# A change to a kernel

A Trainium2 kernel in raw Bass. Each change is traced through the code before it is run; then its result is given, and at the end why.

## The inputs

From the reference program:

~~~python
kernel_name = 'mk_gnn_ffn_d1_gnn_r8_6ed4af'
~~~

The reference program's inputs, by name, type and shape:

~~~text
x: float32 [6250, 256]
src: int32 [206250]
dst: int32 [206250]
L0_gnn_W: float32 [256, 256]
L0_gnn_a_src: float32 [8, 32]
L0_gnn_a_dst: float32 [8, 32]
L0_gnn_gamma: float32 [256]
L0_gnn_beta: float32 [256]
L0_ffn_gate_w: float32 [256, 16]
L0_ffn_gate_b: float32 [16]
L0_ffn_w1: float32 [16, 256, 512]
L0_ffn_b1: float32 [16, 512]
L0_ffn_w2: float32 [16, 512, 256]
L0_ffn_b2: float32 [16, 256]
L0_ffn_gamma: float32 [256]
L0_ffn_beta: float32 [256]
~~~

## The kernel

This version passes the check below. Parts that the changes do not touch are left out, as marked.

~~~python
from contextlib import ExitStack
import concourse.bass as bass
import numpy as np
from concourse import mybir
F32 = mybir.dt.float32
BF16 = mybir.dt.bfloat16
I32 = mybir.dt.int32
I16 = mybir.dt.int16
U32 = mybir.dt.uint32
ALU = mybir.AluOpType
ACT = mybir.ActivationFunctionType
AX = mybir.AxisListType
P = 128
N, D = 6250, 256
# ... lines 15 to 22 left out
YROW = D + 2
GRP = 7
NGRP = TILES // GRP
# ... lines 26 to 47 left out
SEGS = 2 * TILES + 1
# ... lines 49 to 51 left out
EXPERTS, FF = 16, 512
KD, KF = D // P, FF // P
# ... lines 54 to 57 left out
FFN_BODY = 4
FFN_LAG = 3
FFN_AHEAD = 3
FFN_SPARE = FFN_LAG + FFN_BODY + FFN_AHEAD
DROWS = PADFFN + FFN_SPARE * P
FFN_LIST = 128
LIST_AT = 4 * EXPERTS
DUMP = 2 * TILES * P
FFN_TILES = MAXFFN + FFN_LAG + FFN_BODY
MINFFN = 2 * N // P
WLOADS = ((0, 2), (2, 4), (4, 8), (8, 12), (12, 16))
# ... lines 69 to 86 left out
def build(nc, x, src, dst, W, a_src, a_dst, gamma, beta, gate_w, gate_b, w1, b1, w2, b2, fgamma, fbeta, out, stage=9):
    ctx = ExitStack()
    with ctx:
# ... lines 90 to 99 left out
        y_rows = nc.dram_tensor("y_rows", [(TILES + 1) * P, YROW], F32).ap()
# ... lines 101 to 103 left out
        ident = sb("ident", [P, P])
        zeroed = sem("zeroed")
        norms = Norms(sem)
        w_in = [sem(f"w_in{q}") for q in range(len(WLOADS))]
# ... lines 108 to 114 left out
        nmr = nsb("nmr", [P, TILES])
# ... lines 116 to 119 left out
        finish = Finish(nc, nodes, turn_taken, x_all, ident, rstd, nmr, gates, gw, gb, y_rows, listing)
        with ExitStack() as graph:
            acc = graph.enter_context(nc.sbuf_tensor("acc", [P, TILES, SUM], F32))
            finish.acc = acc
            with ExitStack() as first_tile, ExitStack() as edge:
# ... lines 125 to 133 left out
                with ExitStack() as lists:
# ... lines 135 to 144 left out
                    turn = lsb("turn", [P, SEGS + 1])
                    stage1(nc, x, src, dst, W, a_src, a_dst, table, src_pad, dst_pad, dst_half, x_all, acc, ident,
                           node_iota, node_id, neg_first, mean_var, rstd, nmr, norms, raw_sc, lo_f, lo_i,
                           chunk_range, unsorted, y_rows, listing, zeroed, finish, step_no, ones, turn)
                    opening = Opening(nc, first_tile, src_pad, dst_pad, dst_half, table, ident, lo_i, neg_main)
                    stage2(nc, opening, node_id, step_no, ones, turn, ident, table, schedule, zeroed, raw_sc, dst_tab, lo_f, chunk_range, unsorted, neg_first,
                           neg_main, counts, seg_max, finish, gamma, beta, gate_w, gate_b)
                    with nc.cleanup_on_exit():
                        bounds(nc, opening, table, schedule, src_pad, dst_pad, ident, node_iota, neg_first, dst_tab, dst_split,
                               counts, seg_max)
                        overflow(nc, opening, table, schedule, src_pad, dst_pad, acc, ident, node_iota, neg_first, dst_tab, counts)
                stage3(nc, opening, table, src_pad, dst_pad, dst_half, finish, node_iota, node_id, neg_main, dst_split, lo_i)
        w1_sb = right("w1_sb", [P, EXPERTS, KD, FF])
        w2_sb = right("w2_sb", [P, EXPERTS, KF, D])
        b1T = right("b1T", [P, EXPERTS, KF])
        put_all, get_all = right("put_all", [P, FFN_LIST], dt=I32), right("get_all", [P, FFN_LIST], dt=I32)
        expert_l, passes_i = right("expert_l", [1, FFN_LIST + 4], dt=I32), right("passes_i", [P, 2], dt=I32)
        second = right("second", [P, FFN_LIST])
        get_at, xt = right("get_at", [P, FFN_BODY], dt=I32), right("xt", [P, FFN_BODY, YROW])
        x_in = [sem(f"x5_in{i}") for i in range(FFN_BODY)]
        last_tiles(nc, finish, finish.base, listing, y_rows, w1, w2, b1, w1_sb, w2_sb, b1T, w_in, put_all, get_all,
                   expert_l, passes_i, second, get_at, xt, x_in, right, listers)
# ... lines 167 to 170 left out
        stage6(nc, b1T, b2, w1, w2, w1_sb, w2_sb, w_in, y_rows, chosen, ident, put_all, get_all, second, expert_l, passes_i, get_at, xt, x_in,
# ... lines 172 to 174 left out
def stage1(nc, x, src, dst, W, a_src, a_dst, table, src_pad, dst_pad, dst_half, x_all, acc, ident, node_iota, node_id,
           neg_first, mean_var, rstd, nmr, norms, raw_sc, lo_f, lo_i, chunk_range, unsorted, y_rows,
           listing, zeroed, finish, step_no, ones_2, turn):
    with ExitStack() as ctx:
# ... lines 179 to 215 left out
        xn = sb("xn", [P, GRP, D])
        xnT = sb("xnT", [P, GRP, D])
        rows = sb("rows", [P, GRP, D])
        ps_t = [pb(f"ps_t{i}", [P, 512]) for i in range(2)]
        ps_h = [pb(f"ps_h{i}", [P, 512]) for i in range(4)]
        x_in = [sem(f"x_in{i}") for i in range(NGRP)]
        w_in = sem("w_in")
# ... lines 223 to 251 left out
        def _(sp):
            def x_rows(g):
                t0 = g * GRP
                nt = GRP if g < NGRP - 1 else GRP - 1
                sp.dma_start(x_all[:, t0:t0 + nt, :],
                             x[t0 * P:(t0 + nt) * P, :].rearrange("(t p) d -> p t d", p=P)).then_inc(x_in[g], 16)
# ... lines 258 to 275 left out
            for g in range(2, NGRP):
                x_rows(g)
            sp.dma_start(x_all[0:LAST, FULL, :], x[FULL * P:N, :]).then_inc(x_in[NGRP - 1], 16)
            for it in range(1):
                for k in range(GRP):
                    sp.wait_ge(rows_ready, k + 1)
                    sp.dma_start(table[k * P:(k + 1) * P, 0:D], rows[:, k, :]).then_inc(rows_out[k], 16)
            with sp.Fori(1, NGRP) as it:
                for k in range(GRP):
                    sp.wait_ge(rows_ready, it * GRP + (k + 1))
                    sp.dma_start(table[bass.ds(it * (GRP * P) + k * P, P), 0:D], rows[:, k, :]).then_inc(rows_out[k], 16)
            sp.wait_ge(acc_zero, 1)
            sp.dma_start(y_rows[TILES * P:(TILES + 1) * P, :], acc[:, 0, 0:YROW]).then_inc(zeroed, 16)
            sp.dma_start(listing.rearrange("(p c) -> p c", p=P),
                         acc[:, :, :].rearrange("p t s -> p (t s)")[:, 0:DROWS // P]).then_inc(zeroed, 16)
            for k in range(GRP):
                sp.wait_ge(rows_out[k], 16 * NGRP)
            sp.wait_ge(edges_out, 48)
        @block.gpsimd
        def _(pool):
            pool.memset(ident[:, :], 0.0).then_inc(consts, 1)
            pool.memset(a_blk[:, :, :], 0.0).then_inc(consts, 1)
            pool.wait_ge(consts, 2)
            pool.affine_select(out=ident[:, :], in_=ident[:, :], compare_op=ALU.not_equal, fill=1.0, base=0,
# ... lines 300 to 317 left out
            pool.memset(turn[:, :], 1.0).then_inc(consts, 1)
            pool.wait_ge(consts, 13)
            pool.memset(turn[:, 0:1], 0.0).then_inc(consts, 1)
            pool.memset(turn[:, TILES:TILES + 1], -float(FULL)).then_inc(consts, 1)
            pool.memset(turn[:, TILES + 1:TILES + 2], 0.0).then_inc(consts, 1)
            pool.memset(turn[:, SEGS:SEGS + 1], 0.0).then_inc(consts, 1)
# ... lines 324 to 335 left out
        def _(act):
            act.dma_start(w_ext[:, :, 0:D], W.rearrange("(a p) n -> p a n", p=P)).then_inc(w_in, 16)
            act.dma_start(a_col[:, 0, :], a_src.rearrange("(a h) d -> (h d) a", a=2)).then_inc(w_in, 16)
            act.dma_start(a_col[:, 1, :], a_dst.rearrange("(a h) d -> (h d) a", a=2)).then_inc(w_in, 16)
            def root(g):
                act.wait_ge(norms.var_ready, g + 1)
                act.activation(rstd[:, g * GRP:(g + 1) * GRP], nmr[:, g * GRP:(g + 1) * GRP], ACT.Sqrt).then_inc(norms.std_ready, 1)
            def norm(g, k):
# ... lines 344 to 348 left out
                act.activation(xn[:, k, :], x_all[:, t, :], ACT.Identity,
                               bias=nmr[:, t:t + 1], scale=rstd[:, t:t + 1]).then_inc(xn_ready, 1)
            def turned(g, k):
# ... lines 352 to 355 left out
                act.activation(xnT[:, k, :], ps_t[t % 2][:, 0:D], ACT.Copy).then_inc(xnT_ready, 1)
            act.preload_act_table(ACT.Sqrt)
            for a in range(2):
                act.wait_ge(w_tr, a + 1)
                act.activation(w_T[:, a, :], ps_t[a][:, 0:D], ACT.Copy).then_inc(w_tr_copied, 1)
# ... lines 361 to 365 left out
            for g in range(NGRP):
                for k in range(GRP):
                    if k < GRP - 1:
                        norm(g, k + 1)
                    elif g < NGRP - 1:
                        norm(g + 1, 0)
                    turned(g, k)
                    if k == 2 and g < NGRP - 1:
# ... lines 374 to 376 left out
        def _(dve):
# ... lines 378 to 382 left out
            def feature_stats(g):
                dve.wait_ge(x_in[g], 16 if g < NGRP - 1 else 32)
                group_stats(dve, link, lambda k: x_all[:, g * GRP + k, :], stats, mv, spare, mean_var, g)
                dve.tensor_scalar(nmr[:, g * GRP:(g + 1) * GRP], mean_var[:, g * GRP:(g + 1) * GRP, 1], EPS, None,
                                  ALU.add).then_inc(norms.var_ready, 1)
            def feature_scale(g):
# ... lines 389 to 391 left out
                dve.scalar_tensor_tensor(nmr[:, at], mean_var[:, at, 0], -1.0, rstd[:, at], ALU.mult,
                                         ALU.mult).then_inc(norms.scale_ready, 1)
            def score_columns():
                dve.wait_ge(w_in, 48)
# ... lines 396 to 439 left out
            def first_edges():
# ... lines 441 to 446 left out
                for c in range(2):
                    dve.tensor_scalar(part_diag[0:TILES, c, :], ident[0:TILES, 0:TILES], parts[0:TILES, c:c + 1], None,
# ... lines 449 to 456 left out
            def projected(g, ks):
                for k in ks:
# ... lines 459 to 462 left out
                    dve.tensor_copy(rows[:, k, :], ps_h[k % 4][:, 0:D]).then_inc(rows_ready, 1)
# ... lines 464 to 502 left out
        def _(pe):
            pe.wait_ge(consts, 3)
            pe.wait_ge(w_in, 48)
            for j in range(2):
                for k in range(2):
                    last = pe.transpose(ps_t[j][:, k * P:(k + 1) * P], w_ext[:, k, j * P:(j + 1) * P], ident[:, :])
# ... lines 509 to 517 left out
            def turn(g, k):
                t = g * GRP + k
                pe.wait_ge(xn_ready, t + 1)
                if t >= 2:
                    pe.wait_ge(xnT_ready, t - 1)
                for a in range(2):
                    last = pe.transpose(ps_t[t % 2][:, a * P:(a + 1) * P], xn[:, k, a * P:(a + 1) * P], ident[:, :])
                last.then_inc(xn_tr, 1)
# ... lines 526 to 550 left out
            turn(0, 0)
            for g in range(NGRP):
                for k in range(GRP):
                    if k < GRP - 1:
                        turn(g, k + 1)
                    elif g < NGRP - 1:
                        turn(g + 1, 0)
# ... lines 558 to 561 left out
def stage2(nc, opening, node_id, step_no, ones, turn, ident, table, schedule, zeroed, raw_sc, dst_tab, lo_f, chunk_range, unsorted, neg_first, neg_main, counts,
           seg_max, finish, gamma, beta, gate_w, gate_b):
    with ExitStack() as ctx:
# ... lines 565 to 569 left out
        S = SEGS
        B = SEGS + 1
# ... lines 572 to 612 left out
        def _(act):
            opening.cast(act)
            opening.sources(act, ps_edges)
            act.wait_ge(main_ready, 1)
            opening.relative(act, ps_edges)
            opening.rows(act)
        @block.tensor
        def _(pe):
            pe.wait_ge(best_ready, 1)
            pe.transpose(ps_best[0:2 * HEADS, 0:P], best[:, :, :].rearrange("p a h -> p (a h)"), ident[:, :]).then_inc(best_turned, 1)
# ... lines 623 to 626 left out
        def _(dve):
# ... lines 628 to 633 left out
            dve.tensor_scalar(best_diag[:, :], ident[0:2 * HEADS, 0:2 * HEADS], best_col[:, 0:1], None, ALU.mult).then_inc(best_ready, 1)
# ... lines 635 to 665 left out
            link(dve.tensor_scalar(steps_i[:, :], steps_i[:, :], P.bit_length() - 1, None, ALU.arith_shift_right))
# ... lines 667 to 684 left out
            dve.tensor_scalar(counts[:, 0:1], counts[:, 0:1], QUAD.bit_length() - 1, None, ALU.arith_shift_right).then_inc(counts_ready, 1)
            dve.tensor_scalar(counts[:, 2:3], counts[:, 2:3], QUAD.bit_length() - 1, None, ALU.arith_shift_right).then_inc(counts_ready, 1)
            dve.tensor_scalar(counts[:, 1:2], counts[:, 1:2], 10, None, ALU.arith_shift_right).then_inc(counts_ready, 1)
# ... lines 688 to 691 left out
            def steps(v):
                return v.unsqueeze(2).to_broadcast([P, K, B])
            with dve.Fori(0, blocks) as b:
                link.loop(b, 0, 10)
                link(dve.tensor_tensor(ge[:, :, :], steps(step_no[:, :]), segments(first[:, :]), ALU.is_ge))
# ... lines 697 to 700 left out
                link(dve.tensor_tensor(at[:, :, :], ge[:, :, :], segments(turn[:, :]), ALU.mult))
# ... lines 702 to 723 left out
class Opening:
    def __init__(self, nc, ctx, src_pad, dst_pad, dst_half, table, ident, lo_i, neg_main):
# ... lines 726 to 729 left out
        self.src_pad, self.dst_pad, self.table, self.ident = src_pad, dst_pad, table, ident
# ... lines 731 to 747 left out
    def rows(self, act):
        act.wait_ge(self.row_in, 16)
        act.activation(self.hotT[:, :], self.dst_row[:, :], ACT.Abs, bias=self.neg_id[:, 0:1]).then_inc(self.apart_ready, 1)
        act.wait_ge(self.apart_ready, 1)
        act.activation(self.hotT[:, :], self.hotT[:, :], ACT.Relu, bias=1.0, scale=-1.0).then_inc(self.hotT_ready, 1)
# ... lines 753 to 755 left out
    def edges_up(self, pe, bank):
        pe.wait_ge(self.cast_ready, 1)
        pe.transpose(bank[:, D:D + 2 * WCH], self.edges_f[:, :], self.ident[0:2 * WCH, 0:2 * WCH]).then_inc(self.turned_up, 1)
    def sources(self, act, bank):
        act.wait_ge(self.turned_up, 1)
        for g in range(NG):
            act.activation(self.idx[g][:, :], bank[:, D + GSTART[g]:D + GSTART[g] + GROUPS[g]], ACT.Copy).then_inc(self.idx_ready, 1)
    def relative(self, act, bank):
        act.activation(self.rel[:, :], bank[:, D + WCH:D + 2 * WCH], ACT.Identity,
                       bias=self.neg_main[:, 0:1]).then_inc(self.rel_ready, 1)
    def gathers(self, pool, g):
        pool.wait_ge(self.idx_ready, g + 1)
        for k in range(GROUPS[g]):
            pool.indirect_dma_start(self.gat[:, GSTART[g] + k, :], None, self.table,
                                    bass.IndirectOffsetOnAxis(ap=self.idx[g][:, k:k + 1], axis=0)).then_inc(self.landed[g], 16)
class Steps:
    def __init__(self, nc, ctx, name, schedule, src_pad, dst_pad):
# ... lines 773 to 780 left out
        self.done, self.sp_turn = sem("step_done"), sem("sp_turn")
# ... lines 782 to 785 left out
    def fetch(self, sp, q):
        sp.dma_start(self.row[:, :], self.schedule[bass.ds(q >> ((ROWSTEPS // QUAD).bit_length() - 1), 1), :]).then_inc(self.row_in, 16)
        sp.wait_ge(self.row_in, q * 16 + 16)
        sp.sem_inc(self.sp_turn, 1)
        for k in range(QUAD):
            pos = sp.value_load(self.row[0:1, bass.ds(self.place(q, k), 1)], min_val=0, max_val=E)
            for to, of in ((self.src_i, self.src_pad), (self.dst_i, self.dst_pad)):
                sp.dma_start(to[:, k:k + 1], of[bass.ds(pos, P)].rearrange("(p e) -> p e", e=1)).then_inc(self.edges_in, 16)
        sp.wait_ge(self.done, q * QUAD + QUAD)
        sp.sem_inc(self.sp_turn, 1)
def bounds(nc, opening, table, schedule, src_pad, dst_pad, ident, node_iota, neg_first, dst_tab, dst_split, counts, seg_max):
    with ExitStack() as ctx:
# ... lines 798 to 830 left out
        def _(sp):
            steps = step_count(sp)
            with sp.If(steps > 0):
                with sp.Fori(0, steps) as it:
                    each.fetch(sp, it)
                sp.sem_inc(each.sp_turn, 1)
        @block.gpsimd
        def _(pool):
            opening.gathers(pool, 1)
            steps = step_count(pool)
            with pool.If(steps > 0):
                with pool.Fori(0, steps) as it:
                    pool.wait_ge(each.edges_in, it * (32 * QUAD) + 32 * QUAD)
                    pool.sem_inc(pool_turn, 1)
                    for k in range(QUAD):
                        pool.indirect_dma_start(gat[:, k, :], None, table,
                                                bass.IndirectOffsetOnAxis(ap=each.src_i[:, k:k + 1], axis=0)).then_inc(landed[k], 16)
        @block.tensor
        def _(pe):
            steps = step_count(pe)
            with pe.If(steps > 0):
                pe.wait_ge(ones_ready, 1)
                with pe.Fori(0, steps) as it:
                    for k in range(QUAD):
                        n = it * QUAD + k + 1
                        pe.wait_ge(hot_ready, n)
                        pe.transpose(ps_hot[:, 0:P], hot[:, :], ident[:, :]).then_inc(hot_tr, 1)
# ... lines 858 to 864 left out
        def _(dve):
            link = Chain(dve, dve_chain)
            dve.memset(ones[:, :], 1.0).then_inc(ones_ready, 1)
            steps = step_count(dve)
            with dve.If(steps > 0):
                def heads(v):
                    return v.unsqueeze(1).to_broadcast([P, HEADS // 2, P])
                def step(it, k):
# ... lines 873 to 881 left out
                    dve.tensor_tensor(diag[:, :, :], ident[:, :].unsqueeze(1).to_broadcast([P, HEADS, P]),
# ... lines 883 to 893 left out
                with dve.Fori(0, steps) as it:
# ... lines 895 to 910 left out
def overflow(nc, opening, table, schedule, src_pad, dst_pad, acc, ident, node_iota, neg_first, dst_tab, counts):
    with ExitStack() as ctx:
# ... lines 913 to 945 left out
        def _(sp):
            with sp.Fori(0, step_count(sp)) as it:
                each.fetch(sp, it)
        @block.gpsimd
        def _(pool):
            opening.gathers(pool, 2)
            with pool.Fori(0, step_count(pool)) as it:
                pool.wait_ge(each.edges_in, it * (32 * QUAD) + 32 * QUAD)
                pool.sem_inc(pool_turn, 1)
                for k in range(QUAD):
                    pool.indirect_dma_start(gat[:, k, :], None, table,
                                            bass.IndirectOffsetOnAxis(ap=each.src_i[:, k:k + 1], axis=0)).then_inc(landed[k], 16)
# ... lines 958 to 966 left out
        def _(pe):
            def step(it, k):
# ... lines 969 to 971 left out
                pe.transpose(ps_hot[:, 0:P], hot[:, :], ident[:, :]).then_inc(hot_tr, 1)
# ... lines 973 to 1008 left out
def stage3(nc, opening, table, src_pad, dst_pad, dst_half, finish, node_iota, node_id, neg_main, dst_split, lo_i):
    with ExitStack() as ctx:
# ... lines 1011 to 1024 left out
        ps_t = pb("ps_t_f", [P, 512])
# ... lines 1026 to 1035 left out
        pool_turn = sp_turn = finish.turn_taken
# ... lines 1037 to 1046 left out
        def over_tiles(eng, body, link=None):
# ... lines 1048 to 1057 left out
        def _(sp):
            def window(t):
                return sp.value_load(lo_i[0:1, bass.ds(t, 1)], min_val=0, max_val=E)
            def edges(t):
                lo = window(t)
                sp.wait_ge(cast_ready, t)
                sp.sem_inc(sp_turn, 1)
# ... lines 1065 to 1067 left out
            def tile(t, head, old, last=False):
                if not head:
                    lo = window(t)
                    sp.wait_ge(hotT_ready, t)
                    sp.sem_inc(sp_turn, 1)
# ... lines 1073 to 1075 left out
                if old >= 3:
                    finish.record(sp, t - 3, sp_turn)
            over_tiles(sp, tile)
        @block.gpsimd
        def _(pool):
            def tile(t, head, old, last=False):
# ... lines 1082 to 1084 left out
                for g in range(NG):
# ... lines 1086 to 1089 left out
                    for k in range(groups[g]):
# ... lines 1091 to 1093 left out
                        pool.indirect_dma_start(gat[:, GSTART[g] + k, :], None, table,
                                                bass.IndirectOffsetOnAxis(ap=idx[g][:, k:k + 1], axis=0)).then_inc(landed[g], 16)
            over_tiles(pool, tile)
        @block.scalar
        def _(act):
            act.preload_act_table(ACT.Exp)
            def rows(t):
                act.wait_ge(row_in, t * 16 + 16)
                act.wait_ge(look_done, t * NG)
                act.activation(hotT[:, :], dst_row[:, :], ACT.Abs, bias=neg_id[:, bass.ds(t, 1)]).then_inc(apart_ready, 1)
                act.wait_ge(apart_ready, t + 1)
                act.activation(hotT[:, :], hotT[:, :], ACT.Relu, bias=1.0, scale=-1.0).then_inc(hotT_ready, 1)
# ... lines 1106 to 1109 left out
            def sources(t, g):
                act.wait_ge(turned_up, t + 1)
                act.wait_ge(landed[g], t * (16 * GROUPS[g]))
                act.activation(idx[g][:, :], ps_t[:, D + GSTART[g]:D + GSTART[g] + GROUPS[g]], ACT.Copy).then_inc(idx_ready, 1)
            def relative(t):
                act.wait_ge(hot_ready, t * NG)
                act.activation(rel[:, :], ps_t[:, D + WCH:D + 2 * WCH], ACT.Identity,
                               bias=neg_main[:, bass.ds(t, 1)]).then_inc(rel_ready, 1)
            def tile(t, head, old, last=False):
# ... lines 1119 to 1125 left out
                for g in range(NG):
# ... lines 1127 to 1130 left out
                    if g == 1 and old >= 2:
                        finish.norm_outer(act, t - 2)
                        finish.turned(act, t - 2, ps_t)
# ... lines 1134 to 1138 left out
                    if g == NG - 1 and not last:
                        rows(t + 1)
# ... lines 1141 to 1145 left out
                    if not last:
                        sources(t + 1, g)
# ... lines 1148 to 1153 left out
        def _(pe):
            by_chunk = hotT[:, :].rearrange("n (j p) -> n j p", p=P)
            def edges_up(t):
                pe.wait_ge(cast_ready, t + 1)
                pe.wait_ge(rel_ready, t)
                pe.transpose(ps_t[:, D:D + 2 * WCH], edges_f[:, :],
                             finish.ident[0:2 * WCH, 0:2 * WCH]).then_inc(turned_up, 1)
# ... lines 1161 to 1183 left out
            def tile(t, head, old, last=False):
                if not last:
                    edges_up(t + 1)
                for g in range(NG):
# ... lines 1188 to 1194 left out
                    if g == 0 and old >= 2:
                        finish.turn(pe, t - 2, ps_t)
# ... lines 1197 to 1261 left out
        last = dve.bn_stats(stats[:, k, :], source(k))
# ... lines 1263 to 1265 left out
        last = dve.bn_aggr(mv[:, k, :], stats[:, k, :])
# ... lines 1267 to 1272 left out
class Finish:
    def __init__(self, nc, ctx, turn_taken, x_all, ident, rstd, nmr, gates, gw, gb, y_rows, lists):
# ... lines 1275 to 1278 left out
        self.x_all, self.acc, self.ident, self.rstd, self.nmr = x_all, None, ident, rstd, nmr
        self.gates, self.gw, self.gb, self.y_rows, self.lists = gates, gw, gb, y_rows, lists
        self.gam_sb, self.bet_sb = sb("gam", [P, D]), sb("bet", [P, D])
        self.xn, self.num, self.z, self.low = sb("xn_f", [P, D]), sb("num", [P, SUM]), sb("z", [P, D]), sb("low", [P, D])
# ... lines 1283 to 1290 left out
        self.ones_sq, self.before = sb("ones_sq", [P, P], BF16), sb("before", [P, P], BF16)
# ... lines 1292 to 1314 left out
        self.sent, self.listed = sem("sent"), sem("listed")
# ... lines 1316 to 1348 left out
    def x(self, a):
        return one(self.x_all[:, bass.ds(a, 1), :])
# ... lines 1351 to 1353 left out
    def average(self, dve, link, a):
# ... lines 1355 to 1361 left out
        link(dve.tensor_tensor(num, num, self.xn[:, :], ALU.add))
# ... lines 1363 to 1386 left out
    def scale_outer(self, dve, link, a):
        dve.wait_ge(self.std2_ready, a + 1)
        link(dve.reciprocal(self.rstd[:, bass.ds(a, 1)], self.std2[:, :]))
        dve.scalar_tensor_tensor(self.nmr[:, bass.ds(a, 1)], self.mv2[:, 0:1], -1.0, self.rstd[:, bass.ds(a, 1)],
                                 ALU.mult, ALU.mult).then_inc(self.scale2_ready, 1)
    def choose(self, dve, link, a, ps_route, c=0):
# ... lines 1393 to 1405 left out
    def place(self, dve, link, a, ps_route, iota):
# ... lines 1407 to 1419 left out
        if not (isinstance(a, int) and a == 0):
# ... lines 1421 to 1447 left out
    def scatter(self, pool, a, n):
        m = LAST if a == FULL else P
        pool.wait_ge(self.spots_ready, n + 1)
        for c in range(2):
            pool.indirect_dma_start(self.lists.rearrange("(r e) -> r e", e=1),
                                    bass.IndirectOffsetOnAxis(ap=self.at_i[0:m, n, c:c + 1], axis=0),
# ... lines 1454 to 1457 left out
    def norm_inner(self, act, a):
        if not (isinstance(a, int) and a == 0):
            act.wait_ge(self.var1_ready, a)
        act.activation(self.xn[:, :], self.x(a), ACT.Identity, bias=self.nmr[:, bass.ds(a, 1)],
                       scale=self.rstd[:, bass.ds(a, 1)]).then_inc(self.xn_ready, 1)
    def root_inner(self, act, a):
        act.wait_ge(self.var1_ready, a + 1)
        act.activation(self.std1[:, :], self.var1[:, :], ACT.Sqrt).then_inc(self.std1_ready, 1)
    def root_outer(self, act, a):
        act.wait_ge(self.var2_ready, a + 1)
        act.activation(self.std2[:, :], self.var2[:, :], ACT.Sqrt).then_inc(self.std2_ready, 1)
    def centre(self, act, a):
        act.wait_ge(self.scale1_ready, a + 1)
        act.activation(self.z[:, :], self.num[:, 0:D], ACT.Identity, bias=self.nmr1[:, :],
                       scale=self.rstd1[:, :]).then_inc(self.z_ready, 1)
# ... lines 1473 to 1483 stand in the diff
        act.activation(self.yT[:, :], ps_t[:, 0:D], ACT.Copy).then_inc(self.yT_ready, 1)
# ... lines 1485 to 1494 stand in the diff
        if shared and not (isinstance(a, int) and a == 0):
            pe.wait_ge(self.list_ready, a)
        for d in range(KD):
            pe.matmul(ps_route[:, 0:EXPERTS], self.yT[:, d * P:(d + 1) * P], self.gw[:, d, :], start=(d == 0), stop=False)
        pe.matmul(ps_route[:, 0:EXPERTS], self.ones_row[:, :], self.gb[:, :], start=False, stop=True).then_inc(self.logits_done, 1)
    def ranks(self, pe, a, ps_route):
        pe.wait_ge(self.both_ready, a + 1)
        pe.matmul(ps_route[:, EXPERTS:2 * EXPERTS], self.before[:, :], self.both_h[:, :], start=True, stop=True)
        pe.matmul(ps_route[:, 2 * EXPERTS:3 * EXPERTS], self.ones_sq[:, :], self.both_h[:, :],
                  start=True, stop=True).then_inc(self.ranks_done, 1)
    def fill(self, pe, a, ps_route):
        pe.wait_ge(self.entries, a * 2 + 2)
        for c in range(2):
# ... lines 1508 to 1517 stand in the diff
        self.keep(sp, a, turn)
        sp.wait_ge(self.list_ready, a + 1)
        sp.sem_inc(turn, 1)
        self.keep_gates(sp, a)
        for e in range(EXPERTS):
            at = sp.value_load(self.base_i[0:1, e:e + 1], min_val=0, max_val=DROWS - P)
            sp.dma_start(self.lists[bass.ds(at, P)].unsqueeze(0), self.list_f[e:e + 1, :]).then_inc(self.listed, 16)
def load_weights(eng, q, w1, w2, w1_sb, w2_sb, w_in):
    e = slice(*WLOADS[q])
    eng.dma_start(w1_sb[:, e, :, :].rearrange("p e a f -> p (e a) f"),
                  w1[e, :, :].rearrange("e (a p) f -> p (e a) f", p=P)).then_inc(w_in[q], 16)
    eng.dma_start(w2_sb[:, e, :, :].rearrange("p e a f -> p (e a) f"),
                  w2[e, :, :].rearrange("e (a p) f -> p (e a) f", p=P)).then_inc(w_in[q], 16)
def last_tiles(nc, finish, base, lists, y_rows, w1, w2, b1, w1_sb, w2_sb, b1T, w_in, put_all, get_all,
               expert_l, passes_i, second, get_at, xt, x_in, right, listers):
    with ExitStack() as ctx:
# ... lines 1534 to 1541 left out
        ident = finish.ident
        tile_of, region = right("tile_of", [P, 1], listers), right("region", [P, X1], listers)
        lane, spare_id = right("lane5", [P, P], listers), right("spare_id", [P, P], listers)
        ps_t = pb("ps_t_l", [P, 512])
# ... lines 1546 to 1556 left out
        owner = sb("owner5", [P, 1])
        mine = sb("mine5", [P, X1])
        part = sb("part5", [P, 2, X1])
        found = sb("found5", [P, 2])
        row_f = sb("row_f5", [P, 1])
        row_i = sb("row_i5", [P, 1], I32)
        held = sb("held5", [P, 1])
        ids_f = sb("ids_f", [P, P])
        here = sb("here5", [P, P])
        passes_f = sb("passes_f", [P, 1])
        b1_in = sem("b1_in")
        consts, dve_chain = sem("consts5"), sem("dve_chain_l")
        steps, turned, ids_in = sem("steps5"), sem("turned5"), sem("ids_in")
        sp_turn = pool_turn = finish.turn_taken
        block = ctx.enter_context(nc.Block(no_gpsimd_drain=True))
        a, b = FULL - 1, FULL
# ... lines 1573 to 1584 stand in the diff
                finish.keep_gates(sp, t)
        @block.gpsimd
        def _(pool):
            pool.iota(tile_of[:, :], pattern=[[0, 1]], base=0, channel_multiplier=1,
                      allow_small_or_imprecise_dtypes=True).then_inc(consts, 1)
            pool.iota(region[:, :], pattern=[[CAP, X1]], base=0, channel_multiplier=0,
                      allow_small_or_imprecise_dtypes=True).then_inc(consts, 1)
            pool.iota(lane[:, :], pattern=[[1, P]], base=0, channel_multiplier=0,
                      allow_small_or_imprecise_dtypes=True).then_inc(consts, 1)
            pool.iota(spare_id[:, :], pattern=[[2, P]], base=DUMP, channel_multiplier=0,
                      allow_small_or_imprecise_dtypes=True).then_inc(consts, 1)
            pool.wait_ge(finish.listed, 16 * EXPERTS * (a - 1))
            for n in range(3):
                finish.scatter(pool, a - 1 + n, n)
            pool.wait_ge(steps, 1)
            pool.wait_ge(finish.put, 96)
            pool.sem_inc(pool_turn, 1)
            pool.indirect_dma_start(ids_f[:, :], None, lists.rearrange("(r e) -> r e", e=P),
                                    bass.IndirectOffsetOnAxis(ap=row_i[:, 0:1], axis=0)).then_inc(ids_in, 16)
            pool.wait_ge(finish.sent, 16 * TILES)
# ... lines 1605 to 1613 stand in the diff
            finish.root_outer(act, a)
            finish.centre(act, b)
            finish.norm_outer(act, a)
            act.preload_act_table(ACT.Exp)
            finish.turned(act, a, ps_t)
# ... lines 1619 to 1625 stand in the diff
            finish.odds(act, b, 1)
            act.wait_ge(turned, 1)
            act.activation(b1T[:, :, :].rearrange("p e a -> p (e a)"), ps_b1[:, 0:EXPERTS * KF], ACT.Copy)
        @block.tensor
# ... lines 1630 to 1636 stand in the diff
            pe.wait_ge(b1_in, 16)
            pe.transpose(ps_b1[:, 0:EXPERTS * KF], b1_rows[:, :],
                         ident[0:EXPERTS * KF, 0:EXPERTS * KF]).then_inc(turned, 1)
            pe.wait_ge(steps, 2)
            pe.transpose(ps_ids[0:1, P:2 * P], owner[:, 0:1], ident[:, :]).then_inc(turned, 1)
            pe.wait_ge(steps, 3)
            pe.transpose(ps_ids[:, 0:P], ids_f[:, :], ident[:, :]).then_inc(turned, 1)
        @block.vector
        def _(dve):
            link = Chain(dve, dve_chain)
            finish.scale_inner(dve, link, b)
            finish.scale_outer(dve, link, a)
            finish.affine(dve, link, ps_affine)
            finish.lift(dve, link, b)
            finish.spots_of_listed(dve, link)
            finish.join(dve, link, b)
# ... lines 1653 to 1663 left out
            link(dve.tensor_scalar(need_i[:, :], need_i[:, :], P.bit_length() - 1, None, ALU.arith_shift_right))
# ... lines 1665 to 1674 left out
            link(dve.scalar_tensor_tensor(row_f[:, :], found[:, 0:1], 1.0 / P, tile_of[:, :], ALU.mult, ALU.add))
            dve.tensor_scalar(row_i[:, :], row_f[:, :], float(DROWS // P - 1), None, ALU.min).then_inc(steps, 1)
            finish.weigh(dve, link, a, b)
            link(dve.tensor_scalar(passes_f[:, :], begin[:, EXPERTS:X1], float(FFN_LAG + FFN_BODY - 1), None, ALU.add))
            link(dve.tensor_copy(passes_i[:, 0:1], passes_f[:, :]))
            link(dve.tensor_scalar(passes_i[:, 0:1], passes_i[:, 0:1], FFN_BODY.bit_length() - 1, None, ALU.arith_shift_right))
            link(dve.tensor_scalar(passes_i[:, 1:2], passes_i[:, 0:1], float(FFN_BODY), -float(FFN_LAG), ALU.mult, ALU.add))
            link(dve.tensor_reduce(owner[:, :], mine[:, 1:X1], AX.X, ALU.add))
            dve.tensor_scalar(owner[:, :], owner[:, :], float(EXPERTS - 1), None, ALU.min).then_inc(steps, 1)
            link(dve.scalar_tensor_tensor(held[:, :], tile_of[:, :], -float(P), found[:, 1:2], ALU.mult, ALU.add))
            link(dve.tensor_scalar(here[:, :], lane[:, :], held[:, 0:1], None, ALU.is_lt))
            dve.wait_ge(turned, 2)
            dve.tensor_copy(expert_l[0:1, 4:L + 4], ps_ids[0:1, P:2 * P])
            dve.wait_ge(ids_in, 16)
            link(dve.tensor_tensor(ids_f[:, :], ids_f[:, :], spare_id[:, :], ALU.subtract))
            link(dve.tensor_tensor(ids_f[:, :], ids_f[:, :], here[:, :], ALU.mult))
# ... lines 1691 to 1698 stand in the diff
    with ExitStack() as ctx:
        def sb(name, shape, dt=F32):
            return ctx.enter_context(nc.sbuf_tensor(name, shape, dt))
        def pb(name, shape, dt=F32):
            return ctx.enter_context(nc.psum_tensor(name, shape, dt))
        def sem(name):
            return ctx.enter_context(nc.semaphore(name))
        B = FFN_BODY
        b2_t = sb("b2_t", [P, B, D])
        put_at = sb("put_at", [P, B], I32)
        gate = sb("gate", [P, B])
        minus_y = sb("minus_y", [P, 2, D])
        xT = sb("xT", [P, 2, D])
        w1_t = sb("w1_t", [P, 2, KD, FF])
        hidT = sb("hidT", [P, 2, FF])
        o_sb = sb("o_sb", [P, 2, D])
# ... lines 1715 to 1718 left out
        get_ready = sem("get_ready")
        put_ready = sem("put_ready")
        x_tr = sem("x_tr")
# ... lines 1722 to 1724 left out
        hT_ready = sem("hT_ready")
        o_done = sem("o_done")
        o_added = sem("o_added")
        o_ready = sem("o_ready")
        o_out = sem("o_out")
        gate_ready = sem("gate_ready")
        pool_turn = act_turn = turn_taken
        w_ready = sem("w_ready")
        block = ctx.enter_context(nc.Block(no_gpsimd_drain=True))
        MAXPASS = (MAXFFN + FFN_LAG + B - 1) // B
        def pass_count(eng):
            return eng.value_load(passes_i[0:1, 0:1], min_val=3, max_val=MAXPASS)
        def expert(eng, i, back):
            return eng.value_load(expert_l[0:1, bass.ds(i + (4 - back), 1)], min_val=0, max_val=EXPERTS - 1)
        @block.sync
        def _(sp):
# ... lines 1741 to 1766 stand in the diff
                if not (isinstance(i, int) and i == 0):
                    pool.wait_ge(o_out, i * 16)
                pool.sem_inc(pool_turn, 1)
                pool.indirect_dma_start(chosen, bass.IndirectOffsetOnAxis(ap=put_at[:, s:s + 1], axis=0),
                                        o_sb[:, o, :], None).then_inc(o_out, 16)
# ... lines 1772 to 1778 stand in the diff
                    fetch((k + FFN_AHEAD) % B, it * B + k + FFN_AHEAD, False)
            pool.wait_ge(o_out, delivered * 16)
            for k in range(B):
                pool.wait_ge(x_in[k], passes * 16 + (16 if k < FFN_AHEAD else 0))
            pool.sem_inc(pool_turn, 1)
        @block.scalar
        def _(act):
            act.preload_act_table(ACT.Relu)
            passes = pass_count(act)
            def load_b2(s, i, e):
                act.dma_start(b2_t[:, s, :], b2[bass.ds(e, 1), :].to_broadcast([P, D])).then_inc(b2_in[s], 16)
            def step(k, i, head):
                s = k % 2
                act.wait_ge(x_tr, i + 1)
                if not (head and i < 2):
                    act.wait_ge(h_done, i - 1)
                act.activation(xT[:, s, :], ps_x[s][:, 0:D], ACT.Copy).then_inc(xT_ready, 1)
                if not (head and i < 2):
# ... lines 1797 to 1799 left out
                    for j in range(KF):
                        last = act.activation(hidT[:, s, j * P:(j + 1) * P], ps_ht[s][:, j * P:(j + 1) * P], ACT.Relu,
                                              bias=b1T[:, bass.ds(e, 1), j:j + 1].rearrange("p a b -> p (a b)"))
# ... lines 1803 to 1817 left out
        def _(pe):
            passes = pass_count(pe)
            def step(k, i, head):
                s, o = k % 2, 1 - k % 2
                pe.wait_ge(x_in[k], 16 * (i // B + 1) if head else (i - k) * (16 // B) + 16)
                if not (head and i < 2):
                    pe.wait_ge(xT_ready, i - 1)
                for a in range(KD):
                    last = pe.transpose(ps_x[s][:, a * P:(a + 1) * P], xt[:, k, a * P:(a + 1) * P], ident[:, :])
                last.then_inc(x_tr, 1)
# ... lines 1828 to 1837 left out
                if not (head and i < 3):
# ... lines 1839 to 1842 left out
                    for j in range(KF):
                        last = pe.matmul(ps_o[o][:, 0:D], hidT[:, o, j * P:(j + 1) * P],
                                         w2_sb[:, bass.ds(e, 1), j, :].rearrange("p a b -> p (a b)"),
# ... lines 1846 to 1853 left out
        def _(dve):
            passes = pass_count(dve)
            def sources(s, i):
                dve.tensor_copy(get_at[:, s:s + 1], get_all[:, bass.ds(i, 1)]).then_inc(get_ready, 1)
            def first_weight(k, i, head, back):
                if not (head and i < 2):
                    dve.wait_ge(h_done, i - 1)
                e = expert(dve, i - back, -back)
                dve.wait_ge(w_ready, (e >> 1) + 1)
                dve.tensor_copy(w1_t[:, k % 2, :, :], one4(w1_sb[:, bass.ds(e, 1), :, :])).then_inc(w1_ready, 1)
            def step(k, i, head):
                o = 1 - k % 2
                if not (head and i < 3):
                    if not (head and i < 5):
                        dve.wait_ge(o_out, (i - 4) * 16)
                    dve.tensor_copy(put_at[:, (k - 3) % B:(k - 3) % B + 1], put_all[:, bass.ds(i - 3, 1)]).then_inc(put_ready, 1)
                    dve.wait_ge(b2_in[(k - 3) % B], 16 * ((i - 3) // B + 1) if head else (i - 3 - (k - 3) % B) * (16 // B) + 16)
                    dve.wait_ge(o_done, i - 2)
                    dve.tensor_tensor(o_sb[:, o, :], ps_o[o][:, 0:D], b2_t[:, (k - 3) % B, :], ALU.add).then_inc(o_added, 1)
                    dve.wait_ge(o_added, i - 2)
                    dve.wait_ge(gate_ready, i - 2)
                    dve.scalar_tensor_tensor(o_sb[:, o, :], o_sb[:, o, :], gate[:, (k - 3) % B:(k - 3) % B + 1],
                                             minus_y[:, o, :], ALU.mult, ALU.subtract).then_inc(o_ready, 1)
                first_weight(k + 1, i + 1, head and i < 1, 1)
                if not (head and i < 1):
                    b = (k - 1) % B
                    dve.wait_ge(x_tr, i)
                    if not (head and i < 3):
                        dve.wait_ge(o_ready, i - 2)
                    dve.scalar_tensor_tensor(gate[:, b:b + 1], xt[:, b, D + 1:YROW], second[:, bass.ds(i - 1, 1)], xt[:, b, D:D + 1],
# ... lines 1884 to 1890 stand in the diff
                    dve.tensor_tensor(x_all[:, (i - 1) * GRP:i * GRP, :], x_all[:, (i - 1) * GRP:i * GRP, :],
                                      spread_tiles(param[:, :]), ALU.add)
            first_weight(0, 0, True, 0)
            for i in range(2 * B):
                step(i % B, i, True)
            with dve.Fori(2, passes) as it:
                for k in range(B):
                    step(k, it * B + k, False)
def stage7(nc, gam, scale_in, chosen, out, x_all):
    with ExitStack() as ctx:
        def sb(name, shape, dt=F32):
            return ctx.enter_context(nc.sbuf_tensor(name, shape, dt))
        def sem(name):
            return ctx.enter_context(nc.semaphore(name))
        SIZE = (3, 5, 7, 7, 7, 7, 7, 4, 2)
        AT = (0, 3, 8, 15, 22, 29, 36, 43, 47, TILES)
# ... lines 1907 to 1916 left out
        ps_norm = [ctx.enter_context(nc.psum_tensor(f"ps_norm{b}", [P, MOST + 1, D], F32)) for b in range(2)]
# ... lines 1918 to 1952 left out
        def _(act):
            def norm(g):
# ... lines 1955 to 1957 left out
                for k in range(SIZE[g]):
                    t = AT[g] + k
                    rows = rows_in(t)
                    act.activation(ps_norm[g % 2][0:rows, k, :], back[0:rows, t, 0, :], ACT.Identity,
                                   bias=nmr_g[0:rows, k:k + 1], scale=rstd_g[0:rows, k:k + 1]).then_inc(norm_ready, 1)
# ... lines 1963 to 1985 left out
        def _(dve):
            link = Chain(dve, dve_chain)
            def sums(g):
# ... lines 1989 to 1992 left out
                for k in range(SIZE[g]):
                    rows = rows_in(AT[g] + k)
                    dve.bn_stats(stats[0:rows, k, :], back[0:rows, AT[g] + k, 0, :]).then_inc(stats_read, 1)
# ... lines 1996 to 2007 left out
            def finish(g):
                rows = ps_norm[g % 2][:, 0:SIZE[g], :]
# ... lines 2010 to 2012 left out
                link(dve.tensor_tensor(rows, rows, spread_tiles(gam[:, :], SIZE[g]), ALU.mult))
                if g >= 2:
                    dve.wait_ge(out_sent[g % 2], 16 * (g // 2))
                dve.tensor_tensor(normed[:, g % 2, 0:SIZE[g], :], rows, x_all[:, AT[g]:AT[g + 1], :], ALU.add).then_inc(out_ready, 1)
# ... lines 2017 to 2039 left out
~~~

## The check

Each version is built for the chip and then run in the instruction-level simulator with its race detector on. The run must end, and the outputs must be finite and agree with the reference within bounds. A version can fail by a data race, a semaphore race, a deadlock, NaN or inf, wrong values, a read of memory that it has not written, or a refusal by the build. The simulator fills memory that was never written with NaN and refuses most reads of bytes that still belong to an earlier tile.

## Change 1, to the kernel above

~~~diff
--- before.py
+++ after.py
@@ -1473,11 +1473,11 @@
     def lower(self, act, a):
         act.wait_ge(self.low_ready, a + 1)
         act.activation(self.low[:, :], self.low[:, :], ACT.Exp).then_inc(self.exp_ready, 1)
-    def norm_outer(self, act, a):
+    def norm_outer(self, act, a, y=None):
         act.wait_ge(self.scale2_ready, a + 1)
-        if not (isinstance(a, int) and a == 0):
+        if y is None and not (isinstance(a, int) and a == 0):
             act.wait_ge(self.sent, a * 16)
-        act.activation(self.y[:, :], self.x(a), ACT.Identity, bias=self.nmr[:, bass.ds(a, 1)],
+        act.activation((self.y if y is None else y)[:, :], self.x(a), ACT.Identity, bias=self.nmr[:, bass.ds(a, 1)],
                        scale=self.rstd[:, bass.ds(a, 1)]).then_inc(self.y_ready, 1)
     def turned(self, act, a, ps_t):
         act.wait_ge(self.y_tr, a + 1)
@@ -1485,10 +1485,10 @@
     def odds(self, act, a, c=0):
         act.wait_ge(self.diff_ready, a + 1)
         act.activation(self.ediff[:, c:c + 1], self.diff[:, c:c + 1], ACT.Exp).then_inc(self.ediff_ready, 1)
-    def turn(self, pe, a, ps_t):
+    def turn(self, pe, a, ps_t, y=None):
         pe.wait_ge(self.y_ready, a + 1)
         for d in range(KD):
-            last = pe.transpose(ps_t[:, d * P:(d + 1) * P], self.y[:, d * P:(d + 1) * P], self.ident[:, :])
+            last = pe.transpose(ps_t[:, d * P:(d + 1) * P], (self.y if y is None else y)[:, d * P:(d + 1) * P], self.ident[:, :])
         last.then_inc(self.y_tr, 1)
     def vote(self, pe, a, ps_route, shared=True):
         pe.wait_ge(self.yT_ready, a + 1)
@@ -1508,10 +1508,10 @@
             last = pe.matmul(ps_route[0:EXPERTS, LIST_AT:LIST_AT + P], self.named[:, c, :], self.spots[:, c, :],
                              start=(c == 0), stop=(c == 1))
         last.then_inc(self.list_done, 1)
-    def keep(self, sp, a, turn):
+    def keep(self, sp, a, turn, y=None):
         sp.wait_ge(self.y_ready, a + 1)
         sp.sem_inc(turn, 1)
-        sp.dma_start(self.y_rows[bass.ds(a * P, P), 0:D], self.y[:, :]).then_inc(self.sent, 16)
+        sp.dma_start(self.y_rows[bass.ds(a * P, P), 0:D], (self.y if y is None else y)[:, :]).then_inc(self.sent, 16)
     def keep_gates(self, sp, a):
         sp.dma_start(self.y_rows[bass.ds(a * P, P), D:YROW], one(self.gates[:, bass.ds(a, 1), :])).then_inc(self.gates_out, 16)
     def record(self, sp, a, turn):
@@ -1573,12 +1573,11 @@
         @block.sync
         def _(sp):
             finish.keep(sp, a - 1, sp_turn)
+            finish.keep_gates(sp, a - 1)
             sp.dma_start(b1_rows[:, :], b1.rearrange("e (a p) -> (e a) p", p=P)).then_inc(b1_in, 16)
+            finish.keep(sp, a, sp_turn)
             load_weights(sp, 0, w1, w2, w1_sb, w2_sb, w_in)
-            finish.keep_gates(sp, a - 1)
-            finish.keep(sp, a, sp_turn)
-            finish.keep(sp, b, sp_turn)
-            load_weights(sp, 1, w1, w2, w1_sb, w2_sb, w_in)
+            finish.keep(sp, b, sp_turn, finish.xn)
             sp.wait_ge(finish.gates_ready, 1)
             sp.sem_inc(sp_turn, 1)
             for t in (a, b):
@@ -1605,9 +1604,9 @@
             pool.wait_ge(finish.gates_out, 16 * TILES)
             pool.wait_ge(steps, 4)
             pool.sem_inc(pool_turn, 1)
-            for i in range(FFN_AHEAD):
+            for i in range(FFN_BODY):
                 pool.indirect_dma_start(xt[:, i, :], None, y_rows,
-                                        bass.IndirectOffsetOnAxis(ap=get_at[:, i:i + 1], axis=0)).then_inc(x_in[i], 16)
+                                        bass.IndirectOffsetOnAxis(ap=get_all[:, i:i + 1], axis=0)).then_inc(x_in[i], 16)
         @block.scalar
         def _(act):
             finish.root_inner(act, b)
@@ -1619,7 +1618,7 @@
             finish.lower(act, b)
             act.preload_act_table(ACT.Sqrt)
             finish.root_outer(act, b)
-            finish.norm_outer(act, b)
+            finish.norm_outer(act, b, finish.xn)
             finish.turned(act, b, ps_t)
             act.preload_act_table(ACT.Exp)
             finish.odds(act, a)
@@ -1630,7 +1629,7 @@
         def _(pe):
             finish.turn(pe, a, ps_t)
             finish.vote(pe, a, ps_route[0])
-            finish.turn(pe, b, ps_t)
+            finish.turn(pe, b, ps_t, finish.xn)
             finish.ranks(pe, a, ps_route[0])
             finish.vote(pe, b, ps_route[1], shared=False)
             finish.ranks(pe, b, ps_route[1])
@@ -1691,8 +1690,8 @@
             dve.tensor_tensor(ids_f[:, :], ids_f[:, :], spare_id[:, :], ALU.add).then_inc(steps, 1)
             dve.wait_ge(turned, 3)
             link(dve.tensor_copy(put_all[:, :], ps_ids[:, 0:P]))
-            dve.tensor_scalar(get_at[:, 0:FFN_AHEAD], put_all[:, 0:FFN_AHEAD], 1, None, ALU.arith_shift_right).then_inc(steps, 1)
-            link(dve.tensor_scalar(get_all[:, :], put_all[:, :], 1, None, ALU.arith_shift_right))
+            dve.tensor_scalar(get_all[:, :], put_all[:, :], 1, None, ALU.arith_shift_right).then_inc(steps, 1)
+            dve.wait_ge(steps, 4)
             link(dve.scalar_tensor_tensor(second[:, :], get_all[:, :], -2.0, put_all[:, :], ALU.mult, ALU.add))
 def stage6(nc, b1T, b2, w1, w2, w1_sb, w2_sb, w_in, y_rows, chosen, ident, put_all, get_all, second, expert_l, passes_i, get_at, xt, x_in,
            turn_taken, fbeta, fgamma, param, scale_in, x_all):
@@ -1741,26 +1740,28 @@
             sp.dma_start(param[:, :], fbeta.unsqueeze(0).to_broadcast([P, D])).then_inc(scale_in, 16)
             sp.wait_ge(w_in[0], 32)
             sp.sem_inc(w_ready, 1)
-            for k in range(FFN_AHEAD):
+            for k in range(B):
                 sp.wait_ge(x_in[k], 16)
-            for q in range(2, len(WLOADS)):
-                load_weights(sp, q, w1, w2, w1_sb, w2_sb, w_in)
+            load_weights(sp, 1, w1, w2, w1_sb, w2_sb, w_in)
             for q in range(1, len(WLOADS)):
+                if q + 1 < len(WLOADS):
+                    load_weights(sp, q + 1, w1, w2, w1_sb, w2_sb, w_in)
                 sp.wait_ge(w_in[q], 32)
                 sp.sem_inc(w_ready, (WLOADS[q][1] - WLOADS[q][0]) // 2)
-            sp.wait_ge(get_ready, NGRP + 2)
+            sp.wait_ge(get_ready, NGRP + 2 - FFN_BODY)
             sp.dma_start(param[:, :], fgamma.unsqueeze(0).to_broadcast([P, D])).then_inc(scale_in, 16)
         @block.gpsimd
         def _(pool):
             passes = pass_count(pool)
             delivered = pool.value_load(passes_i[0:1, 1:2], min_val=3 * B - FFN_LAG, max_val=MAXPASS * B - FFN_LAG)
             def fetch(s, i, head):
-                pool.wait_ge(get_ready, i - FFN_AHEAD + 1)
                 if not head:
-                    pool.wait_ge(x_tr, i - B + 1)
+                    pool.wait_ge(get_ready, i - (B + FFN_AHEAD) + 1)
+                pool.wait_ge(x_tr, i - B + 1)
                 pool.sem_inc(pool_turn, 1)
+                rows = get_all[:, i:i + 1] if head else get_at[:, s:s + 1]
                 pool.indirect_dma_start(xt[:, s, :], None, y_rows,
-                                        bass.IndirectOffsetOnAxis(ap=get_at[:, s:s + 1], axis=0)).then_inc(x_in[s], 16)
+                                        bass.IndirectOffsetOnAxis(ap=rows, axis=0)).then_inc(x_in[s], 16)
             def deliver(s, o, i):
                 pool.wait_ge(put_ready, i + 1)
                 pool.wait_ge(o_ready, i + 1)
@@ -1772,7 +1773,8 @@
             for i in range(B):
                 if i >= FFN_LAG:
                     deliver((i - FFN_LAG) % B, (i - FFN_LAG) % 2, i - FFN_LAG)
-                fetch((i + FFN_AHEAD) % B, i + FFN_AHEAD, i + FFN_AHEAD < B)
+                if i + FFN_AHEAD >= B:
+                    fetch((i + FFN_AHEAD) % B, i + FFN_AHEAD, True)
             with pool.Fori(1, passes) as it:
                 for k in range(B):
                     deliver((k - FFN_LAG) % B, (k - FFN_LAG) % 2, it * B + (k - FFN_LAG))
@@ -1884,7 +1886,8 @@
                                              ALU.mult, ALU.add)
                     dve.scalar_tensor_tensor(minus_y[:, o, :], xt[:, b, 0:D], second[:, bass.ds(i - 1, 1)], xt[:, b, 0:D],
                                              ALU.mult, ALU.subtract).then_inc(gate_ready, 1)
-                sources((k + FFN_AHEAD) % B, i + FFN_AHEAD)
+                if not (head and i < B):
+                    sources((k + FFN_AHEAD) % B, i + FFN_AHEAD)
                 if head and 1 <= i <= NGRP:
                     if i == 1:
                         dve.wait_ge(scale_in, 16)
~~~

### Trace

1. Hunks in order.
 - `norm_outer`, `turn` and `keep` gain an optional `y`; without it they use `self.y`.
 - SP in `last_tiles`: `keep_gates(sp, a - 1)` and `keep(sp, a, ...)` move up, tile `b` is kept from `finish.xn`, and weight load 1 leaves this block.
 - Pool in `last_tiles`: four gathers instead of three into `xt[:, 0..3]`, with offsets from `get_all`, semaphores `x_in[0..3]`.
 - ACT and PE use `finish.xn` for tile `b`.
 - DVE: the `get_at` write goes; `get_all` carries the fourth `steps` increment; a wait on `steps` 4 precedes `second`.
 - `stage6` SP: waits on four `x_in`, loads 1 to 4 interleaved with the `w_in` waits, and the `get_ready` threshold drops by 4.
 - `stage6` Pool: `fetch` drops the `get_ready` wait for head trips, shifts it for the others, and always waits on `x_tr`; index 3 is no longer fetched here.
 - `stage6` DVE: `sources` is skipped for head steps 0 to 3.

2. `finish.xn` as the outer-norm output of tile `b`. Does someone still read the inner-norm value? The reader is `link(dve.tensor_tensor(num, num, self.xn[:, :], ALU.add))` in `average`. The ACT write waits `scale2_ready` b+1, and `scale_outer` comes after that sum in the norm chain of the same tile, with ACT's `centre(act, b)` between. `xn` is `[P, D]` float32, as `turn` and `keep` need. Tile `a` stays in `self.y`, which tile `b` no longer overwrites, so the skipped `sent` wait has no bytes to protect. `turn(pe, b, ...)` and `keep(sp, b, ...)` both wait `y_ready` b+1, which the ACT write raises.

3. SP order in `last_tiles`. `keep_gates(sp, a - 1)` had no wait between itself and `keep(a - 1)` before, and has none now; what it follows is the same. Pool still waits `sent` 16 * TILES and `gates_out` 16 * TILES before gathering from `y_rows`, so all rows have landed by then.

4. Weight loads. Load 0 is in `last_tiles`. In `stage6`, load 1 is issued first; q=1 issues 2 and waits `w_in[1]`; q=2 issues 3; q=3 issues 4; q=4 issues none. Each range is loaded once, each semaphore gets 32, and `w_ready` climbs 1, 2, 4, 6, 8. `first_weight` waits `(e >> 1) + 1`, at most 8. The counts agree.

5. `get_all` as offset. `steps` counts: `row_i` 1, `owner` 2, `ids_f` 3, `get_all` 4. Pool's `pool.wait_ge(steps, 4)` therefore orders the offset read after the write. `second` reads `get_all` after `dve.wait_ge(steps, 4)`, which supplies the wait that the VectorE page of the Trainium skill demands for a same-engine read after write. The offset dtype is I32 and the slice is one element per partition, like `get_at`'s.

6. Counts for non-head fetches. `sources` first runs at step 4, for index 7, then 8, 9, 10 at steps 5 to 7, then on in the loop. `fetch(3, 7, False)` waits `get_ready` 7 - 7 + 1 = 1, the increment of step 4. The middle fetch i=12 waits 6, raised at step 9, which writes index 12. The last index is 4 * passes + 2 on both sides. `x_in` totals: indices 0..4*passes+2 give passes + 1 for slots 0 to 2 and passes for slot 3, as the closing wait asks.

7. The `param` reload. NGRP = 7, so the threshold is 7 + 2 - 4 = 5. Step i raises `get_ready` to i - 3, so 5 comes from step 8, after the step 7 addition that reads `param`. This agrees with the earlier 9.

8. What did the dropped `get_ready` wait order besides the offset? The slot `xt[:, s, :]` has two readers. PE transposes it and raises `x_tr`. DVE in step i reads `xt[:, b, D + 1:YROW]`, `xt[:, b, D:D + 1]` and `xt[:, b, 0:D]` with b = (k - 1) % B, for index i - 1, after `dve.wait_ge(x_tr, i)`. Those reads precede `sources` in the same step.
 - Formerly fetch 4 waited `get_ready` 2, raised by `sources` of step 1, behind the reads of slot 0 on the same engine.
 - For fetch 7 now: `get_ready` 1 comes from step 4, whose reads of slot 3 (index 3) precede it. That one is ordered.
 - For head fetches 4, 5 and 6 the only wait on the slot is `pool.wait_ge(x_tr, i - B + 1)`.

9. Fetch 4 by hand. Pool prologue: i=0 does nothing, as 0 + 3 < 4. At i=1 no `deliver` runs (1 < FFN_LAG); `fetch(0, 4, True)` waits `x_tr` 1, then issues the gather into `xt[:, 0, :]`. DVE step 1 waits for the same `x_tr` 1 and only then reads `xt[:, 0, ...]` into `gate` and `minus_y`. Both are released by the same increment and nothing orders one after the other.

10. Might something else hold Pool back? `pool.sem_inc(pool_turn, 1)` is an increment, not a wait. The `x_in[0]` wait of SP gates weight loads only. On the DVE side the read is later still: step 1 first runs `first_weight(2, 2, False, 1)`, which waits `h_done` 1, so the hidden matmul of index 0 must finish. PE's transpose of index 0 is already behind `x_tr` 1 long before that. So the gather's write of row data for index 4 is free to land before DVE reads index 0's row. Fetch 5 has the same shape: it waits `x_tr` 2 while step 2 reads slot 1, and still no `deliver` precedes it.

11. Fetch 6 follows `deliver(0, 1, 0)`, which waits `o_ready` 1. DVE step 3 raises that before its slot 2 reads, so this does not order them either. Three gathers lack an order against DVE reads.

12. Weighing. The `xn` reuse, weight loads, counts and offsets close. The fault is write-after-read on `xt` slots 0 to 2 in the head trips, present on every schedule because no wait joins the two sides. Wrong gates and residuals would follow, yet the race detector should meet the unordered pair first. The forecast is a data race between Pool's gather into `xt[:, 0, :]` and DVE's reads in step 1.

Verdict before the run: it fails with a data race (chance of passing: 4 in 100).

### Result

The version failed with a data race.

~~~text
RaceCondition: Single-core race (core 0)
READ(xt) without proper synchronization with prior op WRITE(xt) that updates x5_in0 to 32, but this READ only waited on x5_in0 >= 16. The prior op is SDMA packets on SWDGE queue 0 (qPoolDynamic) engines 0,1,2,3,4,5,6,7,8,9,10,11,12,13,14,15 (#1677 on engine 0).
Prior Instruction I-5446 :  PL DMACopy out=[dt.float32@xt_set:[[1032, 128], [1, 258]]] in=[dt.float32@y_rows_set:[[258, 6400], [1, 258]], dt.int32@get_all_set+4:[[128, 128], [1, 1]], R[Pool_last_index_5444]] queue=qPoolDynamic mode=Copy oob_is_err=True cce_op=AluOpType.bypass single_packet=False ant_dge_precooked=False  update:S[x5_in0]+=16
Current Instruction I-6842 : DVE TensorScalarPtr wait:S[x_tr]>=1 out=[dt.float32@gate_set:[[4, 128], [1, 1]]] in=[dt.float32@xt_set+257:[[1032, 128], [1, 1]], dt.float32@second_set:[[128, 128], [1, 1]], dt.float32@xt_set+256:[[1032, 128], [1, 1]]] op0=AluOpType.mult reverse0=False op1=AluOpType.add reverse1=False apply_transpose=False is_tensor_scalar_addr=False is_scalar_tensor_tensor=True is_tensor_tensor_scan=False negate_second_output=False 
~~~

## Trying a fix

Step 9 found this fault. The WRITE is I-5446, the index 4 gather with offsets at get_all_set+4, raising x5_in0 to 32; the READ is I-6842, the gate computation on slot 0 behind x_tr 1 and thus only x5_in0 16. Steps 10 and 11 extend it to slots 1 and 2.

~~~diff
--- before.py
+++ after.py
@@ -1758,4 +1758,6 @@
                 if not head:
                     pool.wait_ge(get_ready, i - (B + FFN_AHEAD) + 1)
+                else:
+                    pool.wait_ge(gate_ready, i - B + 1)
                 pool.wait_ge(x_tr, i - B + 1)
                 pool.sem_inc(pool_turn, 1)
~~~

DVE step j raises gate_ready to j after both reads of slot j - 1. Head fetches 4, 5 and 6 now wait for 1, 2 and 3, so each follows its slot's readers. DVE steps 1 to 3 need no later gather and no o_out, so no cycle appears; fetch 6 formerly waited for step 3 as well. Later fetches keep get_ready. A second hidden fault, in left-out lines or memory reuse, is the remaining risk. Chance of passing: 89 in 100.

The patched version passed the check.

The run bears out the wait on `gate_ready`: the race is gone and no deadlock or hidden fault shows; a chip was not tried. It cures the fault with order that the slot needs, and leaves the `x_tr` wait redundant in head fetches. Given up is the overlap of fetches 4 to 6 with those DVE reads. The forecast's "no cycle appears" rested partly on left-out `h_done` lines. The printed lines show no other place to mend.

## Why change 1 failed

A gather may overwrite an `xt` slot only behind that slot's last reader; the rule comes from the code and the message. Before the change, `pool.wait_ge(get_ready, i - FFN_AHEAD + 1)` gave this order, since `sources` follows the reads in the same DVE step. On a chip index 0's gate and residual could be taken from index 4's row (not run), since no wait in the failing version holds the gather back until those reads are done.

The trace in hindsight. Steps 8 and 9 decided it, and they hold.

Step 11 is false in `deliver(0, 1, 0)`: at i = 3 the call is `deliver((i - FFN_LAG) % B, (i - FFN_LAG) % 2, i - FFN_LAG)`, so `deliver(0, 0, 0)`; its `o_ready` 1 is as stated. Step 3 is false in "what it follows is the same": `keep_gates(sp, a - 1)` formerly also followed the `b1_rows` load and weight load 0, though no wait was among them.

Step 10's "gates weight loads only" is too narrow: on SP the later `w_ready` increments and the `fgamma` load also stand behind the `x_in[0]` wait, though Pool does not. Its reading of `h_done` rests on left-out lines. The failing run bears out the gather of index 4 only; fetches 5 and 6 are not named, and the patched version orders them too.

To carry over. When a prefetch drops a wait that guarded its offset, list every reader of the destination slot and check that the remaining waits, taken together, put the gather behind each of them; here `x_tr` covered PE's transpose but not DVE's later reads of `xt`.
